# A change to a kernel

A Trainium2 kernel in raw Bass. Each change is traced through the code before it is run; then its result is given, and at the end why.

## The inputs

From the reference program:

~~~python
kernel_name = 'mk_lm_tower_d1_tok_ids1024_r4_02018a'
~~~

The reference program's inputs, by name, type and shape:

~~~text
x: int32 [2, 1024]
L0_tok_W: float32 [50257, 256]
L0_attn_Wqkv_w: float32 [768, 256]
L0_attn_Wqkv_b: float32 [768]
L0_attn_out_w: float32 [256, 256]
L0_attn_out_b: float32 [256]
L0_ffn_w1: float32 [8, 256, 1024]
L0_ffn_w2: float32 [8, 1024, 256]
~~~

## The kernel

This version passes the check below. Parts that the changes do not touch are left out, as marked.

~~~python
from contextlib import ExitStack
import concourse.bass as bass
from concourse import mybir
ACT = mybir.ActivationFunctionType
ALU = mybir.AluOpType
AX = mybir.AxisListType
F32 = mybir.dt.float32
BF16 = mybir.dt.bfloat16
I32 = mybir.dt.int32
P = 128
B = 2
S = 1024
D = 256
HD = 16
NEXP = 8
ROUNDS = 3
HG = 4
GROUPS = D // (HD * HG)
GW = HD * HG
BG = B * GROUPS
STEPS = ROUNDS * BG
TB = S // P
NT = B * TB
KS = 96
KM = 99
EPS = 1e-5
KEY_SCALE = HD ** -0.5
NEG = -10000.0
ROW_LOW = -3.0e38
NAT = []
for _i in range(TB):
    for _c in range(1 if _i < 4 else 2):
        _w = P * (_i + 1) if _i < 4 else (512 if _c == 0 else P * (_i - 3))
        _nh = 4 if _w == 128 else 2 if _w == 256 else 1
        for _h in range(0, HG, _nh):
# ... lines 36 to 53 left out
ST_RING, NAT_RING = 3, 4
PROBS = 4
ORDER = """
    B A A B A B A A B B V ctx0 V copy1 max1 B
    A B A A ctx1 B A B B V B A B A A B
    B B V V V B copy0 A B B A A A B parts0 B
    A A B V A B A B B A A B hi A B A
    B rest A V A max0 B A B A A mid B B low A
    A B A V B A B A B A B A A qt0 B A
    B B parts1 V V qt1 V B
"""
def plan_step():
    plan, a, v = [], 0, -2
    chunks = iter([("st", qd, c) for qd in range(NQ) for c in range(len(head_chunks(QUADS[qd][2])[0]))])
    for word in ORDER.split():
        if word == "A":
            plan.append(("nat", a))
            a += 1
        elif word == "B":
# ... lines 73 to 83 left out
def key_unit(n, what, *at):
    k = KEY_UNITS.index((what,) + at)
    if n == STEPS - 1 and k > KEY_UNITS.index(("max", 0)):
        k -= 1
    return 1 + len(KEY_UNITS) * n + k
def max_unit(n, T):
    if T == 0:
        return key_unit(n - 1, "max", 0) if n > 0 else 0
    return key_unit(n, "max", 1)
def exp_unit(n, qd, ci=-1):
# ... lines 94 to 124 stand in the diff
LOADS = len(PIECES_Q) + len(PIECES_K)
CWRITES = 8
QWRITES = 4
PROJ_WRITES = 48
WBASE = PROJ_WRITES // 3 * 16
def wait_alone(eng, sem, value, tally):
    eng.wait_ge(sem, value)
    eng.sem_inc(tally, 1)
class Step:
    def __init__(self, i, off):
        self.i, self.off = i, off
        self.n = 3 * i + off
        self.u = off % 3
        self.q = i + off // 3
    def row_bank(self, c):
        return (NN * self.n + c) % NAT_RING
    def add(self, d):
        return Step(self.i, self.off + d)
def over_steps(step):
    for n in range(STEPS):
        step(Step(0, n), has_ctx=n > 0, has_split=0 < n <= STEPS - BG, has_next=n < STEPS - 1)
def layer(nc, x, tok_w, wqkv, bqkv, out_w, out_b, w1, w2, out):
    with ExitStack() as ctx:
        def sb(name, shape, dt):
            return ctx.enter_context(nc.sbuf_tensor(name, shape, dt))
        def sem(name):
            return ctx.enter_context(nc.semaphore(name))
        q_d = nc.dram_tensor("q_parts", [BG, 3, 2, GW, 512], BF16, kind="Internal").ap()
        k_d = nc.dram_tensor("k_parts", [BG, 3, GW, S], BF16, kind="Internal").ap()
        v_d = nc.dram_tensor("v_rows", [BG, P, TB, GW], F32, kind="Internal").ap()
        ps = ctx.enter_context(nc.psum_tensor("ps", [P, 8, 512], F32))
        ST_BANK, NAT_BANK, PV_BANK = 0, 3, 7
        misc = ps[:, PV_BANK, :]
        h = sb("h", [P, NT, D], F32)
        xT = sb("xT", [P, 2, B * S], F32)
        wn = sb("wn", [P, 6, D], F32)
        wT = sb("wT", [P, 2, 3 * D], F32)
        own = sb("own", [P, 2, D], F32)
        woT = sb("woT", [P, 2, D], F32)
        bias_qk = sb("bias_qk", [P, 4], F32)
        bias_v = sb("bias_v", [P, D], F32)
        bias_o = sb("bias_o", [P, D], F32)
# ... lines 167 to 180 left out
        hn = sb("hn", [P, 4, D], F32)
        vt = sb("vt", [P, 2, GROUPS, 4, GW], F32)
        vin = sb("vin", [P, 3, TB, GW], F32)
        w12 = sb("w12", [P, 2, D], F32)
        work = sb("work", [P, 12288], F32)
        qst = sb("qst", [P, 3, HG * S], BF16)
        kst = sb("kst", [P, 3, HG * S], BF16)
        vst = sb("vst", [P, 3, TB, HG, 2 * HD], F32)
        mx = sb("mx", [P, HG, TB, 2], F32)
        negm = sb("negm", [P, 2, HG * 4], F32)
        mrest = sb("mrest", [P, 2, HG * 4], F32)
        msp = sb("msp", [P, 2, 3, HG * 4], BF16)
# ... lines 193 to 195 left out
        cn = sb("cn", [P, 16, 2, HD], F32)
        crest = sb("crest", [P, 16, 2, HD], F32)
        qn = sb("qn", [P, 3, 16, 2, HD], BF16)
        qT = sb("qT", [P, 3, 512], BF16)
        ctxT = sb("ctxT", [P, 512], F32)
        w1b = work[:, 0:4096].rearrange("p (u k n) -> p u k n", u=2, k=8)
        w2b = work[:, 4096:8192].rearrange("p (u k n) -> p u k n", u=2, k=8)
        w1T = work[:, 8192:12288].rearrange("p (u k n) -> p u k n", u=2, k=8)
# ... lines 204 to 214 stand in the diff
        dchain = sem("dve_chain")
        pchain = sem("pool_chain")
        bias_ready, h_biased = sem("bias_ready"), sem("h_biased")
        var_ready, std_ready = sem("var_ready"), sem("std_ready")
        hn_ready = sem("hn_ready")
        job_done, job_act, job_dve = sem("job_done"), sem("job_act"), sem("job_dve")
        x_hi, x_rest, x_mid, x_lo = sem("x_hi"), sem("x_rest"), sem("x_mid"), sem("x_lo")
        part_out = [sem(f"part_out{r}") for r in range(4)]
        vt_out = [sem(f"vt_out{r}") for r in range(2)]
        v_in = [sem(f"v_in{u}") for u in range(3)]
        v_set = sem("v_set")
        w_first = [sem(f"w_first{e}") for e in range(2)]
        w_second = [sem(f"w_second{e}") for e in range(2)]
        w1_loaded = [sem(f"w1_loaded{r}") for r in range(2)]
        w2_loaded = [sem(f"w2_loaded{r}") for r in range(2)]
        w_turned = sem("w_turned")
        w_mul, w_acc = sem("w_mul"), sem("w_acc")
# ... lines 232 to 237 stand in the diff
        mask_done, prob_used = sem("mask_done"), sem("prob_used")
        pv_copied = sem("pv_copied")
        ctx_turned, den_ready, ctx_ready = sem("ctx_turned"), sem("den_ready"), sem("ctx_ready")
        split_act, split_pool = sem("split_act"), sem("split_pool")
        q_rows = sem("q_rows")
        tail_done, tail_act, tail_dve = sem("tail_done"), sem("tail_act"), sem("tail_dve")
        e_var, e_std = sem("e_var"), sem("e_std")
        e_hn = sem("e_hn")
        pool_tally = sem("pool_tally")
        stored = sem("stored")
        jobs = [("wqkv", kc, half) for kc in range(2) for half in range(2)] + [("wo", 0, 0)]
# ... lines 249 to 257 stand in the diff
            if kind == "turn" and a == 0:
                return 0
            return c + 1 if kind == "qk" and a == 0 and c < 3 else None
        by_dve = [j[0] == "v" for j in jobs]
        def copied(e, k):
            if by_dve[k]:
                e.wait_ge(job_dve, sum(by_dve[:k + 1]))
            else:
                e.wait_ge(job_act, k + 1 - sum(by_dve[:k + 1]))
        def tail_read(e, u):
            if TAIL_BY_ACT[u]:
                e.wait_ge(tail_act, sum(TAIL_BY_ACT[:u + 1]))
            else:
                e.wait_ge(tail_dve, u + 1 - sum(TAIL_BY_ACT[:u + 1]))
# ... lines 272 to 276 left out
            eng.dma_start(w2b[:, e % 2], w2[e].rearrange("(p k) m -> p k m", k=8)).then_inc(landed, 16)
        block = ctx.enter_context(nc.Block())
        @block.sync
        def _(sp):
            sp.dma_start(idx_row[:], x.rearrange("b (k p) -> (b k) p", p=P)).then_inc(in_x, 16)
            sp.dma_start(bias_row[:], bqkv[0:2 * D].rearrange("(m p) -> m p", p=P)).then_inc(in_x, 16)
            for m in range(4):
                for g in range(2):
# ... lines 285 to 292 stand in the diff
                b, half = n // 2, n % 2
                for m in range(4):
                    x_n = 4 * n + m
                    sp.wait_ge(x_lo, x_n + 1)
                    for g in range(2):
                        at = GROUPS * b + 2 * (m % 2) + g
# ... lines 299 to 304 stand in the diff
                sp.dma_start(dst, vt[:, n % 2].rearrange("p g j f -> p g (j f)")).then_inc(vt_out[n % 2], 16)
# ... lines 306 to 311 stand in the diff
                at = s.n % BG
                for k, (pq, pk) in enumerate(zip(PIECES_Q, PIECES_K)):
# ... lines 314 to 319 stand in the diff
                             v_d[at].rearrange("s j f -> s (j f)")).then_inc(v_in[s.u], 16)
            def max_to_stack(s, T):
                sp.wait_ge(key_used, max_unit(s.n, T) + 1)
                for a in range(3):
                    dst = qst[KS + a:KS + a + 1, s.u, 2048 * T:2048 * (T + 1)].rearrange("p (r t) -> p r t", t=P)
                    sp.dma_start(dst, mrow[16 * a:16 * a + 16, T, :]).then_inc(max_in[T], 16)
            def context_out(s):
                sp.wait_ge(ctx_turned, s.n - (STEPS - BG) + 1)
                b, g = s.n % BG // GROUPS, s.n % GROUPS
                for a in range(HG):
                    for T in range(2):
                        row = GW * (g % 2) + HD * a
                        col = S * b + 512 * T
                        sp.dma_start(xT[row:row + HD, g // 2, col:col + 512],
                                     ctxT[32 * a + HD * T:32 * a + HD * (T + 1), :]).then_inc(scratch[s.u], 16)
            def step(s, has_ctx, has_split, has_next, has_load=True):
                max_to_stack(s, 1)
                if has_load:
                    if has_ctx:
# ... lines 339 to 344 stand in the diff
                    c = s.add(-1)
                    at = c.n % BG
                    if not has_split:
                        sp.wait_ge(scratch[c.u], WBASE + 16 * CWRITES * c.q)
                        context_out(c)
                if has_split:
                    sp.wait_ge(q_rows, 2 * c.n + 4)
                    for a in range(HG):
                        sp.dma_start(q_d[at].rearrange("x T (d h) t -> h (T d) x t", h=HG)[a],
                                     qT[32 * a:32 * a + 32]).then_inc(scratch[c.u], 16)
                    sp.sem_inc(scratch[c.u], 16 * (CWRITES - QWRITES))
# ... lines 356 to 374 stand in the diff
                             h[:, 2 * a:2 * a + 2, :]).then_inc(stored, 16)
            sp.wait_ge(stored, 16 * NT // 2)
        @block.gpsimd
        def _(pool):
            count = [0]
            def link(ins):
                count[0] += 1
                ins.then_inc(pchain, 1)
                pool.wait_ge(pchain, count[0])
# ... lines 384 to 414 left out
            for e in range(4, NEXP):
                load_w1(e)
                load_w2(e - 1)
            load_w2(NEXP - 1)
            def bias_h(k):
                if k == 0:
                    pool.wait_ge(hn_ready, 4)
                    pool.wait_ge(in_b, 16 * 2)
                pool.tensor_tensor(h[:, 2 * k:2 * k + 2, :], h[:, 2 * k:2 * k + 2, :],
                                   bias_o[:].unsqueeze(1).broadcast_to([P, 2, D]), ALU.add).then_inc(h_biased, 1)
# ... lines 425 to 436 left out
            def spread_values(s):
# ... lines 438 to 440 left out
                pool.tensor_copy(vst[:, s.u, :, :, 0:HD], vin[:, s.u].rearrange("p j (h d) -> p j h d", d=HD)).then_inc(v_set, 1)
            def step(s, has_ctx, has_split, has_next):
                c = s.add(-1)
                for what, *at in PLAN:
                    if what == "copy" and at[0] == 0 and has_next:
                        spread_values(s.add(1))
                    if what == "parts" and has_next:
                        split_max(s.add(1), at[0])
                    if what == "st" and QUADS[at[0]][4] and at[1] == len(head_chunks(QUADS[at[0]][2])[0]) - 1:
# ... lines 450 to 452 left out
                        v = prob[:, qd % PROBS, 0:HG * pitch].rearrange("p (h c) -> p h c", c=pitch)[:, :, 0:P]
                        pool.affine_select(out=v, in_=v, compare_op=ALU.is_ge, fill=0.0, base=0,
                                           pattern=[[0, HG], [1, P]], channel_multiplier=-1).then_inc(mask_done, 1)
                    if what == "rest" and has_split:
                        wait_alone(pool, split_act, 2 * c.n + 1, pool_tally)
                        pool.tensor_tensor(crest[:], cn[:], qn[:, 0], ALU.subtract).then_inc(split_pool, 1)
                    if what == "low" and has_split:
                        wait_alone(pool, split_act, 2 * c.n + 2, pool_tally)
                        wait_alone(pool, q_rows, 2 * c.n + 2, pool_tally)
                        pool.tensor_tensor(qn[:, 2], crest[:], qn[:, 1], ALU.subtract).then_inc(split_pool, 1)
            spread_values(Step(0, 0))
            split_max(Step(0, 0), 0)
            pool.wait_ge(max_split, 4)
            for r in range(4):
                pool.wait_ge(part_out[r], 16 * 8)
            pool.memset(kst[KS:KM, 2, :], 1.0).then_inc(ones_set, 1)
            pool.wait_ge(ones_set, 3)
            split_max(Step(0, 0), 1)
            for n in range(STEPS):
                step(Step(0, n), has_ctx=n > 0, has_split=0 < n <= STEPS - BG, has_next=n < STEPS - 1)
                if 1 <= n <= NT // 2:
# ... lines 474 to 482 stand in the diff
                act.wait_ge(x_rest, x_n + 1)
                act.copy(parts[x_n % 4][:, 1, :], rs[:, x_n % 2, :]).then_inc(x_mid, 1)
            act.wait_ge(bias_ready, 1)
            x_n = 0
            for k, (kind, a, c) in enumerate(jobs):
                n = norm_ahead(kind, a, c)
                if n is not None:
                    act.wait_ge(var_ready, n + 1)
                    act.activation(std[:, 4 * n:4 * n + 4], var[:, 4 * n:4 * n + 4],
                                   ACT.Sqrt).then_inc(std_ready, 1)
                if not by_dve[k]:
                    act.wait_ge(job_done, k + 1)
                    bank = ps[:, k % RING, :]
                    if kind == "qk":
# ... lines 497 to 500 left out
                    elif kind == "wqkv":
                        w = 512 if c == 0 else 256
                        act.copy(wT[:, a, 512 * c:512 * c + w], bank[:, 0:w]).then_inc(job_act, 1)
                    elif kind == "wo":
                        act.copy(woT[:].rearrange("p k n -> p (k n)"), bank).then_inc(job_act, 1)
                    else:
                        act.copy(xT[:, :, 256 * a:256 * a + 256],
                                 bank.rearrange("p (k n) -> p k n", k=2)).then_inc(job_act, 1)
                if kind == "qk":
# ... lines 510 to 512 left out
                    act.copy(parts[x_n % 4][:, 0, :], xs[:, x_n % 3, :]).then_inc(x_hi, 1)
# ... lines 514 to 516 left out
                if kind == "v" and a % 2 == 0:
                    make_mid(x_n - 1)
            def tail_roots(n, count):
                act.wait_ge(e_var, n + count)
                act.activation(std[:, 4 * n:4 * (n + count)], var[:, 4 * n:4 * (n + count)],
                               ACT.Sqrt).then_inc(e_std, count)
            def copy_max(s, T):
# ... lines 524 to 527 left out
                act.copy(mrow[:, T, :], ps[0:48, ST_BANK + unit % ST_RING, :].bitcast(BF16)[:, 0:P]).then_inc(key_used, 1)
            def exps(s, qd, ci):
# ... lines 530 to 535 left out
                src = ps[:, ST_BANK + unit % ST_RING, 0:n * w].rearrange("p (h c) -> p h c", c=w)
                first = chunks[ci][0] * pitch
                dst = prob[:, qd % PROBS, first:first + n * pitch].rearrange("p (h c) -> p h c", c=pitch)[:, :, 0:w]
                act.activation(dst, src, ACT.Exp).then_inc(key_used, 1)
            def step(s, has_ctx, has_split, has_next):
                c = s.add(-1)
                for what, *at in PLAN:
                    if what == "st":
                        exps(s, *at)
                    if what == "hi" and has_split:
                        act.wait_ge(ctx_ready, 2 * c.n + 2)
                        act.wait_ge(q_rows, 2 * c.n + 1)
                        act.copy(qn[:, 0], cn[:]).then_inc(split_act, 1)
                    if what == "mid" and has_split:
                        act.wait_ge(split_pool, 2 * c.n + 1)
                        act.copy(qn[:, 1], crest[:]).then_inc(split_act, 1)
                    if what == "max" and at[0] == 0 and has_next:
# ... lines 553 to 569 stand in the diff
            def link(ins):
                count[0] += 1
                ins.then_inc(dchain, 1)
                dve.wait_ge(dchain, count[0])
            def norm_stats(n, ready):
                for k in range(4 * n, 4 * n + 4):
                    last = dve.bn_stats(stats[:, k, :], h[:, k, :])
                link(last)
                for k in range(4 * n, 4 * n + 4):
# ... lines 579 to 581 left out
            def normalise(n, root, dst):
                dve.wait_ge(root, n + 1)
                link(dve.reciprocal(rstd[:, 4 * n:4 * n + 4], std[:, 4 * n:4 * n + 4]))
                for k in range(4 * n, 4 * n + 4):
                    last = dve.tensor_scalar(dst[:, k % dst.shape[1], :], h[:, k, :], mv[:, k, 0:1], rstd[:, k:k + 1],
                                             ALU.subtract, ALU.mult)
                return last
            dve.sem_inc(q_rows, 2)
            dve.wait_ge(in_x, 32)
            dve.tensor_copy(idx_f[:], idx_row[:]).then_inc(rows_ready, 1)
            dve.tensor_copy(bias_p[:].rearrange("m (g d h) -> m g d h", d=HD, h=HG),
                            bias_row[:].rearrange("m (g h d) -> m g d h", h=HG, d=HD)).then_inc(rows_ready, 1)
            dve.wait_ge(rows_turned, 1)
            dve.tensor_copy(idx[:], misc[:, 0:NT]).then_inc(idx_ready, 1)
# ... lines 596 to 603 stand in the diff
                    dve.wait_ge(x_lo, x_n - 1)
                dve.tensor_tensor(rs[:, x_n % 2, :], xs[:, x_n % 3, :], parts[x_n % 4][:, 0, :],
                                  ALU.subtract).then_inc(x_rest, 1)
            def make_low(x_n):
                dve.wait_ge(x_mid, x_n + 1)
                dve.tensor_tensor(parts[x_n % 4][:, 2, :], rs[:, x_n % 2, :], parts[x_n % 4][:, 1, :],
                                  ALU.subtract).then_inc(x_lo, 1)
            def turn_w(e, part):
                r = e % 2
                if part == 0:
                    if e < 2:
                        dve.wait_ge(w_first[e], 64)
                    else:
                        dve.wait_ge(w1_loaded[r], 64 * (e // 2))
                        dve.wait_ge(w_mul, e - 1)
                flat = w1b[:, r].rearrange("p b n -> p (b n)")
                for k in range(2 * part, 2 * part + 2):
                    last = dve.transpose(w1T[:, r, k, :], flat[:, k::8])
                last.then_inc(w_turned, 1)
            def row_max(s, c):
                i, half, heads, k0, w, diag = NAT[c]
# ... lines 625 to 627 left out
                src = ps[:, NAT_BANK + s.row_bank(c), 0:w * len(heads)].rearrange("p (h c) -> p h c", c=w)
                dve.tensor_reduce(mx[:, heads[0]:heads[-1] + 1, i, half], src, AX.X, ALU.max).then_inc(nat_used, 1)
            def finish_max(s, T):
# ... lines 631 to 633 left out
                dve.tensor_reduce(negm[:, T].rearrange("p (h i) -> p h i", h=HG), mx[:, :, 4 * T:4 * T + 4, :],
                                  AX.X, ALU.max, negate=True).then_inc(max_neg, 1)
            def first_rows(units):
                for c in units:
                    row_max(Step(0, 0), c)
                    if c in (NAT_HALF - 1, NN - 1):
                        finish_max(Step(0, 0), c // (NN - 1))
            for part in range(4):
                turn_w(0, part)
            x_n = 0
            for k, (kind, a, c) in enumerate(jobs):
                n = norm_ahead(kind, a, c)
                if n is not None:
                    dve.wait_ge(gathered[n], 64)
                    norm_stats(n, var_ready)
# ... lines 649 to 657 stand in the diff
                        make_low(x_n - 1)
                    x_n += 1
                if kind == "v":
                    if a % 2 == 0:
                        make_low(x_n - 1)
                    dve.wait_ge(job_done, k + 1)
                    for r in range(2):
                        blk = 2 * a + r
                        if blk % 4 == 0 and c >= 2:
                            dve.wait_ge(vt_out[c % 2], 16 * (c // 2))
                        last = dve.tensor_tensor(
                            vt[:, c % 2, :, blk % 4, :],
                            ps[:, k % RING, 256 * r:256 * r + 256].rearrange("p (g f) -> p g f", g=GROUPS),
                            bias_v[:].rearrange("p (g f) -> p g f", g=GROUPS), ALU.add)
                    last.then_inc(job_dve, 1)
                for e, part in front_turns(k):
                    turn_w(e, part)
                first_rows(front_nat(k))
            dve.wait_ge(w_mul, NEXP)
            for m in range(2):
                dve.tensor_copy(w12[:, m, :], ps[:, W_BANK[m], 0:D]).then_inc(w_acc, 1)
            first_rows(range(FRONT_NATS, NN))
            def turn_context(s, T):
                dve.wait_ge(prob_used, NQ * s.n + (4 if T == 0 else NQ))
                if not (isinstance(s.n, int) and s.n == 0):
                    dve.wait_ge(ctx_ready, 2 * s.n)
                dve.transpose(cT[:, T].rearrange("p k c -> p (k c)"), ps[:, PV_BANK, :]).then_inc(pv_copied, 1)
            def divide(s, T, split):
                dve.wait_ge(pv_copied, 2 * s.n + T + 1)
                dve.reciprocal(rden[:, T], cT[:, T, :, HD]).then_inc(den_ready, 1)
                dve.wait_ge(den_ready, 2 * s.n + T + 1)
                if T == 0 and split:
                    dve.wait_ge(q_rows, 2 * s.n + 2)
                elif T == 0:
                    dve.wait_ge(q_rows, 2 * (STEPS - BG) + 2)
                    if not (isinstance(s.n, int) and s.n == STEPS - BG):
                        dve.wait_ge(ctx_turned, s.n - (STEPS - BG))
                dve.tensor_tensor(cn[:, :, T, :], cT[:, T, :, 0:HD], rden[:, T].unsqueeze(2).broadcast_to([P, 16, HD]),
                                  ALU.mult).then_inc(ctx_ready, 1)
            def turn_parts(s, lo):
# ... lines 698 to 700 left out
                    return
                dve.wait_ge(split_act, 2 * s.n + 2)
                p = s.add(-1)
                dve.wait_ge(scratch[p.u], WBASE + 16 * CWRITES * (p.q + 1))
                dve.transpose(qT[:, 0:2].rearrange("p a t -> p (a t)"),
                              qn[:, 0:2].rearrange("p a k T d -> p (a k T d)")).then_inc(q_rows, 1)
            def turn_last(s):
                dve.wait_ge(ctx_ready, 2 * s.n + 2)
# ... lines 709 to 714 stand in the diff
                    return
                bank = ps[:, TAIL_BANK[u], :].rearrange("p (k n) -> p k n", k=2)
                dve.wait_ge(tail_done, u + 1)
                dve.tensor_tensor(h[:, 2 * a:2 * a + 2, :], h[:, 2 * a:2 * a + 2, :], bank, ALU.add).then_inc(tail_dve, 1)
                if kind == "out":
                    tail_read(dve, u)
                    for k in range(2 * a, 2 * a + 2):
                        last = dve.bn_stats(stats[:, k, :], h[:, k, :])
# ... lines 723 to 725 left out
                    link(last)
                    if a % 2 == 1:
                        n = a // 2
                        dve.tensor_scalar_add(var[:, 4 * n:4 * n + 4], mv[:, 4 * n:4 * n + 4, 1], EPS).then_inc(e_var, 1)
            def tail_norm(n):
                normalise(n, e_std, hn2).then_inc(e_hn, 1)
            def step(s, has_ctx, has_split, has_next):
                for what, *at in PLAN:
# ... lines 734 to 739 stand in the diff
                        row_max(s.add(1), at[0])
                        if at[0] in (NAT_HALF - 1, NN - 1):
                            finish_max(s.add(1), at[0] // (NN - 1))
                    if what == "copy" and (at[0] == 0 or has_ctx):
                        turn_context(s if at[0] == 0 else s.add(-1), at[0])
                    if what == "ctx" and has_ctx:
# ... lines 746 to 765 stand in the diff
            pe.wait_ge(rows_ready, 2)
            pe.transpose(misc[:, 0:NT], idx_f[:], identf[0:NT, 0:NT])
            pe.transpose(misc[:, NT:NT + 4], bias_p[:], identf[0:4, 0:4]).then_inc(rows_turned, 1)
            def mul_w(e, part):
                r = e % 2
                if part == 0:
                    if e < 2:
                        pe.wait_ge(w_second[r], 16)
                    else:
                        pe.wait_ge(w2_loaded[r], 16 * (e // 2))
                pe.wait_ge(w_turned, 4 * e + part + 1)
                for k in range(2 * part, 2 * part + 2):
                    for m in range(2):
                        last = pe.matmul(ps[:, W_BANK[m], 0:D], w1T[:, r, k, m * P:(m + 1) * P],
                                         w2b[:, r, k, :], start=(e == 0 and k == 0), stop=(e == NEXP - 1 and k == 7))
                if part == 3:
                    last.then_inc(w_mul, 1)
            def row_scores(s, c):
                i, half, heads, k0, w, diag = NAT[c]
                if not (isinstance(s.n, int) and NN * s.n + c < NAT_RING):
                    pe.wait_ge(nat_used, NN * s.n + c - NAT_RING + 1)
                for x_h, a in enumerate(heads):
                    q0 = 2048 * (i // 4) + 512 * a + P * (i % 4)
                    o = ps[:, NAT_BANK + s.row_bank(c), x_h * w:(x_h + 1) * w]
                    last = pe.matmul(o, qst[0:KS, s.u, q0:q0 + P],
                                     kst[0:KS, s.u, S * a + k0:S * a + k0 + w], start=True, stop=not diag)
# ... lines 792 to 794 left out
            def key_scores(s, qd, ci):
# ... lines 796 to 802 left out
                for x_h, a in enumerate(chunks[ci]):
                    t0 = 2048 * T + 512 * a + off
                    last = pe.matmul(ps[:, ST_BANK + unit % ST_RING, x_h * w:(x_h + 1) * w],
                                     kst[0:KM, s.u, S * a + P * j:S * a + P * (j + 1)],
                                     qst[0:KM, s.u, t0:t0 + w], start=True, stop=True)
                last.then_inc(key_ready, 1)
            def values(s, qd):
# ... lines 810 to 818 left out
                for a in range(HG):
                    last = pe.matmul(ps[32 * a:32 * a + 32, PV_BANK, off:off + w], vst[:, s.u, j, a, :],
                                     prob[:, qd % PROBS, a * pitch:a * pitch + w], start=(j == 0), stop=(j == 4 * T + 3))
                last.then_inc(prob_used, 1)
            def turn_max(s, T):
# ... lines 824 to 827 left out
                pe.transpose(ps[0:48, ST_BANK + unit % ST_RING, :].bitcast(BF16)[:, 0:P],
                             msp[:, T].rearrange("p a r -> p (a r)"), identb[:]).then_inc(key_ready, 1)
            def tail_unit(u):
                kind, a = TAIL[u]
                bank = ps[:, TAIL_BANK[u], :]
                before = [v for v in range(u) if TAIL_BANK[v] == TAIL_BANK[u]]
                if before:
                    tail_read(pe, before[-1])
                elif u < TAIL_FIRST:
                    pe.wait_ge(nat_used, NN * STEPS)
                if kind == "norm":
                    pe.wait_ge(e_hn, a // 2 + 1)
                    for kc in range(2):
                        for r in range(2):
                            last = pe.transpose(bank[:, 256 * kc + P * r:256 * kc + P * (r + 1)],
                                                hn2[:, 2 * a + r, kc * P:(kc + 1) * P], identf[:])
                else:
# ... lines 845 to 852 stand in the diff
                        for kc in range(2):
                            last = pe.matmul(bank[:, D * r:D * (r + 1)], xT[:, kc, k * P:(k + 1) * P], w[:, kc, :],
                                             start=(kc == 0), stop=(kc == 1))
                last.then_inc(tail_done, 1)
            def step(s, has_ctx, has_split, has_next):
                nxt, c = s.add(1), s.add(-1)
                if s.n == 2:
                    pe.wait_ge(ones_set, 3)
                for what, *at in PLAN:
                    if what == "nat" and not has_next and at[0] in TAIL_AT:
                        tail_unit(TAIL_AT[at[0]])
                    if what == "nat" and has_next:
# ... lines 865 to 867 left out
                    if what == "st":
                        key_scores(s, *at)
                    if what == "pv" and (at[0] >= 0 or has_ctx):
                        values(*((s, at[0]) if at[0] >= 0 else (c, NQ + at[0])))
                    if what == "max" and at[0] == 0 and has_next:
                        turn_max(nxt, 0)
                    if what == "max" and at[0] == 1:
                        turn_max(s, 1)
            pe.wait_ge(consts, 4)
            for k, (kind, a, c) in enumerate(jobs):
                if k >= RING:
# ... lines 879 to 889 stand in the diff
                                                own[:, o, kc * P:(kc + 1) * P], identf[:])
                elif kind == "turn":
                    pe.wait_ge(hn_ready, a // 2 + 1)
                    for kc in range(2):
                        for r in range(2):
                            last = pe.transpose(bank[:, 256 * kc + P * r:256 * kc + P * (r + 1)],
                                                hn[:, (2 * a + r) % 4, kc * P:(kc + 1) * P], identf[:])
                elif kind == "qk":
                    copied(pe, max(j for j in range(k) if jobs[j][0] == "turn" and jobs[j][1] <= 2 * c + 1))
                    for kc in range(2):
                        last = pe.matmul(bank, wT[:, kc, a * P:(a + 1) * P], xT[:, kc, 512 * c:512 * c + 512],
                                         start=(kc == 0), stop=(kc == 1))
                else:
                    for r in range(2):
                        blk = 2 * a + r
                        for kc in range(2):
                            last = pe.matmul(bank[:, 256 * r:256 * r + 256], xT[:, kc, blk * P:(blk + 1) * P],
                                             wT[:, kc, 2 * D:3 * D], start=(kc == 0), stop=(kc == 1))
                last.then_inc(job_done, 1)
                if k == MUL_LEAD - 1:
                    pe.wait_ge(bias_ready, 1)
                    for part in range(4):
                        mul_w(0, part)
                for e, part in front_muls(k):
                    mul_w(e, part)
                for u in front_nat(k):
                    if u == 0:
                        pe.wait_ge(stack_in[0], 16 * LOADS)
                    row_scores(Step(0, 0), u)
            for c in range(FRONT_NATS, NN):
                if c == FRONT_MAX:
                    for k in range(len(jobs) - RING, len(jobs)):
                        copied(pe, k)
                    turn_max(Step(0, 0), 0)
                row_scores(Step(0, 0), c)
# ... lines 925 to 927 left out
            last_step = Step(0, STEPS - 1)
            values(last_step, NQ - 2)
            values(last_step, NQ - 1)
            for u in range(TAIL_FIRST, len(TAIL)):
                tail_unit(u)
def kernel(**inputs):
# ... lines 934 to 940 left out
    for name in names:
        a = np.ascontiguousarray(inputs[name])
        arrays[f"in_{name}"] = a
        args.append(nc.dram_tensor(f"in_{name}", a.shape, mybir.dt.from_np(a.dtype), kind="ExternalInput").ap())
    args.append(nc.dram_tensor("out", (B, S, D), F32, kind="ExternalOutput").ap())
    layer(nc, *args)
    return run_bass_kernel_spmd(nc, [arrays], core_ids=[0]).results[0]["out"]
~~~

## The check

Each version is built for the chip and then run in the instruction-level simulator with its race detector on. The run must end, and the outputs must be finite and agree with the reference within bounds. A version can fail by a data race, a semaphore race, a deadlock, NaN or inf, wrong values, a read of memory that it has not written, or a refusal by the build. The simulator fills memory that was never written with NaN and refuses most reads of bytes that still belong to an earlier tile.

## Change 1, to the kernel above

~~~diff
--- before.py
+++ after.py
@@ -94,31 +94,33 @@
     return key_unit(n, "st", qd, ci % len(head_chunks(QUADS[qd][2])[0]))
 NAT_HALF = sum(c[0] < 4 for c in NAT)
 MUL_LEAD = 5
-EARLY_JOBS, EARLY_PARTS = 18, 9
+HOLD, EARLY_JOBS, EARLY_PARTS = 4, 18, 10
 NAT_FROM, NAT_PER = 22, 3
 def parts_by(p):
     if p < EARLY_JOBS:
-        return (p + 1) * EARLY_PARTS // EARLY_JOBS
+        return max(0, p + 1 - HOLD) * EARLY_PARTS // (EARLY_JOBS - HOLD)
     late = 4 * (NEXP - 1) - EARLY_PARTS
     return EARLY_PARTS + (p + 1 - EARLY_JOBS) * late // (32 - EARLY_JOBS)
 def front_muls(k):
     p = k - MUL_LEAD
     return [divmod(4 + x, 4) for x in range(parts_by(p - 1), parts_by(p))] if p >= 0 else []
 def front_turns(k):
-    return [(e + 1, part) for e, part in front_muls(k) if e + 1 < NEXP]
+    first = [(1, part) for part in range(4) if k - MUL_LEAD == 2 + part // 2]
+    return first + [(e + 1, part) for e, part in front_muls(k) if e + 1 < NEXP]
 def front_nat(k):
     p = k - MUL_LEAD - NAT_FROM
     return range(NAT_PER * p, NAT_PER * (p + 1)) if p >= 0 else ()
 FRONT_JOBS = MUL_LEAD + 32
 FRONT_NATS = NAT_PER * (FRONT_JOBS - MUL_LEAD - NAT_FROM)
 FRONT_MAX = FRONT_NATS + 5
-TAIL = [("out", a) for a in range(4)]
-TAIL_AT = dict(zip((14, 19, 24, 29), range(len(TAIL))))
+TAIL = [("out", 0), ("out", 1), ("out", 2), ("out", 3), ("norm", 0), ("norm", 1), ("norm", 2), ("norm", 3),
+        ("out", 4), ("out", 5)]
+TAIL_AT = dict(zip((1, 4, 7, 10, 23, 25, 27, 29, 32, 35), range(len(TAIL))))
+ROOTS_AT, NORMS_AT = 17, (19, 21)
 TAIL_FIRST = len(TAIL)
-TAIL += [("norm", 0), ("norm", 1), ("norm", 2), ("norm", 3), ("ffn", 0), ("out", 4), ("out", 5),
-         ("ffn", 1), ("out", 6), ("out", 7), ("ffn", 2), ("ffn", 3),
-         ("norm", 4), ("norm", 5), ("ffn", 4), ("ffn", 5), ("norm", 6), ("norm", 7), ("ffn", 6), ("ffn", 7)]
-TAIL_BANK = [3 + u % 3 if u < TAIL_FIRST else (3, 4, 5, 0, 1, 2)[(u - TAIL_FIRST) % 6] for u in range(len(TAIL))]
+TAIL += [("ffn", 0), ("ffn", 1), ("ffn", 2), ("norm", 4), ("norm", 5), ("ffn", 3), ("out", 6), ("out", 7),
+         ("ffn", 4), ("ffn", 5), ("norm", 6), ("norm", 7), ("ffn", 6), ("ffn", 7)]
+TAIL_BANK = [3 + u % 4 if u < TAIL_FIRST else (3, 4, 5, 6, 0, 1, 2)[(u - TAIL_FIRST) % 7] for u in range(len(TAIL))]
 TAIL_BY_ACT = [kind == "norm" for u, (kind, _) in enumerate(TAIL)]
 PIECES_Q = (0, 1, 2, 0, 1, 0)
 PIECES_K = (0, 0, 0, 1, 1, 2)
@@ -204,11 +206,12 @@
         prob = work[:, 0:2048 * PROBS].rearrange("p (s c) -> p s c", s=PROBS)
         cx = work[:, 8192:12288].rearrange("p (k c) -> p k c", k=NT)
         hn2 = cx
+        ctx_last = crest[:].rearrange("p k T d -> p (k T d)")
         xs = sb("xs", [P, 3, 512], F32)
         rs = cT[:].rearrange("p r k c -> p r (k c)")
         parts = [t[:, 2, 1536 * r:1536 * (r + 1)].rearrange("p (a n) -> p a n", a=3)
                  for t in (qst, kst) for r in range(2)]
-        in_x, in_w, in_b = sem("in_x"), sem("in_w"), sem("in_b")
+        in_x, in_w, in_v, in_b = sem("in_x"), sem("in_w"), sem("in_v"), sem("in_b")
         consts, ones_set = sem("consts"), sem("ones_set")
         rows_ready, rows_turned, idx_ready = sem("rows_ready"), sem("rows_turned"), sem("idx_ready")
         gathered = [sem(f"gathered{n}") for n in range(4)]
@@ -232,6 +235,7 @@
         stack_in = [sem(f"stack_in{u}") for u in range(3)]
         max_in = [sem(f"max_in{T}") for T in range(2)]
         scratch = [sem(f"scratch{u}") for u in range(3)]
+        last_ctx = [sem(f"last_ctx{T}") for T in range(2)]
         nat_ready, nat_used = sem("nat_ready"), sem("nat_used")
         max_neg, max_split = sem("max_neg"), sem("max_split")
         key_ready, key_used = sem("key_ready"), sem("key_used")
@@ -249,9 +253,9 @@
         jobs += [("turn", 0, 0), ("turn", 1, 0)]
         for n in range(4):
             jobs += [("qk", m, n) for m in range(4)]
+            jobs += [("v", 2 * n, n), ("v", 2 * n + 1, n)]
             if n < 3:
                 jobs += [("turn", 2 * n + 2, 0), ("turn", 2 * n + 3, 0)]
-            jobs += [("v", 2 * n, n), ("v", 2 * n + 1, n)]
         RING = 2
         W_BANK = (PV_BANK, 2)
         def norm_ahead(kind, a, c):
@@ -285,8 +289,6 @@
                     row = m * P + g * GW
                     sp.dma_start(wn[g * GW:(g + 1) * GW, m, :],
                                  wqkv[row:row + GW, :].rearrange("(h d) c -> d h c", h=HG)).then_inc(in_w, 16)
-            sp.dma_start(wn[:, 4:6, :], wqkv[2 * D:3 * D, :].rearrange("(m p) c -> p m c", p=P)).then_inc(in_w, 16)
-            sp.dma_start(own[:], out_w.rearrange("(m p) c -> p m c", p=P)).then_inc(in_w, 16)
             sp.dma_start(bias_v[:], bqkv[2 * D:3 * D].partition_broadcast(P)).then_inc(in_b, 16)
             sp.dma_start(bias_o[:], out_b.partition_broadcast(P)).then_inc(in_b, 16)
             def parts_out(n):
@@ -299,6 +301,8 @@
                         dst = q_d[at, :, half] if m < 2 else k_d[at, :, :, 512 * half:512 * half + 512]
                         sp.dma_start(dst.rearrange("a r t -> r a t"),
                                      parts[x_n % 4][g * GW:(g + 1) * GW]).then_inc(part_out[x_n % 4], 16)
+            def values_out(n):
+                b, half = n // 2, n % 2
                 sp.wait_ge(job_dve, 2 * n + 2)
                 at = GROUPS * b
                 dst = v_d[at:at + GROUPS, :, 4 * half:4 * half + 4, :].rearrange("g s j f -> s g (j f)")
@@ -306,6 +310,7 @@
             def parts_landed(b):
                 for r in range(4):
                     sp.wait_ge(part_out[r], 16 * 4 * (b + 1))
+            def values_landed(b):
                 for r in range(2):
                     sp.wait_ge(vt_out[r], 16 * (b + 1))
             def load(s):
@@ -314,6 +319,8 @@
                     rows = slice(k * HD, (k + 1) * HD)
                     sp.dma_start(qst[rows, s.u, :].rearrange("p (T c) -> p T c", T=2), q_d[at, pq].rearrange("T (d h) t -> d T (h t)", h=HG)).then_inc(stack_in[s.u], 16)
                     sp.dma_start(kst[rows, s.u, :], k_d[at, pk].rearrange("(d h) t -> d (h t)", h=HG)).then_inc(stack_in[s.u], 16)
+            def load_values(s):
+                at = s.n % BG
                 if s.n > 2:
                     sp.wait_ge(v_set, s.n - 2)
                 sp.dma_start(vin[:, s.u].rearrange("p j f -> p (j f)"),
@@ -339,6 +346,7 @@
                         sp.wait_ge(prob_used, NQ * s.n)
                         sp.wait_ge(scratch[s.u], WBASE + 16 * CWRITES * (s.q - 1))
                     load(s.add(2))
+                    load_values(s.add(2))
                 if has_next:
                     max_to_stack(s.add(1), 0)
                 if has_ctx:
@@ -356,19 +364,35 @@
             for u in range(3):
                 sp.sem_inc(scratch[u], WBASE)
             parts_out(0)
+            values_out(0)
             parts_out(1)
             parts_landed(0)
             load(Step(0, 0))
+            values_out(1)
             parts_out(2)
             load(Step(0, 1))
+            values_landed(0)
+            load_values(Step(0, 0))
+            load_values(Step(0, 1))
+            values_out(2)
             parts_out(3)
+            values_out(3)
             parts_landed(1)
+            values_landed(1)
             max_to_stack(Step(0, 0), 0)
             for n in range(STEPS):
                 step(Step(0, n), has_ctx=n > 0, has_split=0 < n <= STEPS - BG, has_next=n < STEPS - 1,
                      has_load=n < STEPS - 2)
-            sp.wait_ge(scratch[(STEPS - 1) % 3], WBASE + 16 * CWRITES * ((STEPS - 1) // 3))
-            context_out(Step(0, STEPS - 1))
+            def last_out(T):
+                sp.wait_ge(ctx_turned, BG + T)
+                src = ctxT if T == 0 else ctx_last
+                for a in range(HG):
+                    row = GW * ((GROUPS - 1) % 2) + HD * a
+                    col = S * (B - 1) + 512 * T
+                    sp.dma_start(xT[row:row + HD, (GROUPS - 1) // 2, col:col + 512],
+                                 src[32 * a + HD * T:32 * a + HD * (T + 1), :]).then_inc(last_ctx[T], 16)
+            last_out(0)
+            last_out(1)
             for a in range(NT // 2):
                 tail_read(sp, TAIL.index(("ffn", a)))
                 sp.dma_start(out.rearrange("b (j p) d -> p (b j) d", p=P)[:, 2 * a:2 * a + 2, :],
@@ -474,9 +498,11 @@
                     bias_h(n - 1)
         @block.scalar
         def _(act):
+            act.dma_start(wn[:, 4:6, :], wqkv[2 * D:3 * D, :].rearrange("(m p) c -> p m c", p=P)).then_inc(in_v, 16)
+            act.dma_start(own[:], out_w.rearrange("(m p) c -> p m c", p=P)).then_inc(in_v, 16)
             load_first(act, 0, w_first[0])
-            act.wait_ge(in_w, 16 * 10)
             load_second(act, 0, w_second[0])
+            act.wait_ge(in_w, 16 * 8)
             load_first(act, 1, w_first[1])
             load_second(act, 1, w_second[1])
             def make_mid(x_n):
@@ -553,17 +579,24 @@
                         copy_max(s.add(1), 0)
                     if what == "max" and at[0] == 1:
                         copy_max(s, 1)
+                    if what == "nat" and not has_next:
+                        if at[0] == ROOTS_AT:
+                            tail_roots(0, 2)
+                        if at[0] in TAIL_AT:
+                            tail_copy(TAIL_AT[at[0]])
+            def tail_copy(u):
+                kind, a = TAIL[u]
+                if TAIL_BY_ACT[u]:
+                    act.wait_ge(tail_done, u + 1)
+                    act.copy(xT[:, :, 256 * a:256 * a + 256],
+                             ps[:, TAIL_BANK[u], :].rearrange("p (k n) -> p k n", k=2)).then_inc(tail_act, 1)
             copy_max(Step(0, 0), 0)
             over_steps(step)
-            tail_roots(0, 2)
             for u in range(TAIL_FIRST, len(TAIL)):
                 kind, a = TAIL[u]
                 if (kind, a) in (("norm", 4), ("norm", 6)):
                     tail_roots(a // 2, 1)
-                if TAIL_BY_ACT[u]:
-                    act.wait_ge(tail_done, u + 1)
-                    act.copy(xT[:, :, 256 * a:256 * a + 256],
-                             ps[:, TAIL_BANK[u], :].rearrange("p (k n) -> p k n", k=2)).then_inc(tail_act, 1)
+                tail_copy(u)
         @block.vector
         def _(dve):
             count = [0]
@@ -596,8 +629,6 @@
             link(dve.tensor_copy(bias_qk[:, 0:2], misc[:, NT:NT + 2]))
             dve.tensor_scalar(bias_qk[:, 2:4], misc[:, NT + 2:NT + 4], KEY_SCALE, None, ALU.mult).then_inc(bias_ready, 1)
             link(dve.memset(mx[:], ROW_LOW))
-            dve.wait_ge(in_w, 16 * 10)
-            dve.wait_ge(in_b, 16 * 2)
             def make_rest(x_n):
                 dve.wait_ge(x_hi, x_n + 1)
                 if x_n >= 2:
@@ -649,9 +680,6 @@
                     if n >= 1:
                         dve.wait_ge(job_done, jobs.index(("turn", 2 * n - 1, 0)) + 1)
                     normalise(n, std_ready, hn).then_inc(hn_ready, 1)
-                if kind == "turn" and a == 0:
-                    for part in range(4):
-                        turn_w(1, part)
                 if kind == "qk":
                     make_rest(x_n)
                     if a >= 1:
@@ -709,6 +737,13 @@
                 p = s.add(-1)
                 dve.wait_ge(scratch[p.u], WBASE + 16 * CWRITES * (p.q + 1))
                 dve.transpose(ctxT[:], cn[:].rearrange("p k T d -> p (k T d)")).then_inc(ctx_turned, 1)
+            def turn_half(s, T):
+                dve.wait_ge(ctx_ready, 2 * s.n + T + 1)
+                if T == 0:
+                    p = s.add(-1)
+                    dve.wait_ge(scratch[p.u], WBASE + 16 * CWRITES * (p.q + 1))
+                dst = ctxT[:] if T == 0 else ctx_last
+                dve.transpose(dst, cn[:].rearrange("p k T d -> p (k T d)")).then_inc(ctx_turned, 1)
             def tail_unit(u):
                 kind, a = TAIL[u]
                 if TAIL_BY_ACT[u]:
@@ -734,6 +769,8 @@
                     if what == "nat" and not has_next:
                         if at[0] == 0:
                             dve.wait_ge(h_biased, NT // 2)
+                        if at[0] in NORMS_AT:
+                            tail_norm(NORMS_AT.index(at[0]))
                         if at[0] in TAIL_AT:
                             tail_unit(TAIL_AT[at[0]])
                     if what == "nat" and has_next:
@@ -746,20 +783,23 @@
                         divide(s.add(-1), at[0], has_split)
                     if what == "qt" and has_split:
                         turn_parts(s.add(-1), at[0])
-                    if what == "qt" and at[0] == 0 and has_ctx and not has_split:
+                    if what == "qt" and at[0] == 0 and has_ctx and not has_split and has_next:
                         turn_last(s.add(-1))
+                    if what == "ctx" and at[0] == 1 and not has_next:
+                        turn_last(s.add(-1))
+                    if what == "hi" and not has_next:
+                        divide(s, 0, False)
+                        turn_half(s, 0)
             over_steps(step)
             last_step = Step(0, STEPS - 1)
-            divide(last_step, 0, False)
-            tail_norm(0)
             turn_context(last_step, 1)
             divide(last_step, 1, False)
-            turn_last(last_step)
-            tail_norm(1)
+            turn_half(last_step, 1)
+            tail_norm(2)
             for u in range(TAIL_FIRST, len(TAIL)):
                 tail_unit(u)
-                if TAIL[u] in (("out", 5), ("out", 7)):
-                    tail_norm(TAIL[u][1] // 2)
+                if TAIL[u] == ("ffn", 4):
+                    tail_norm(3)
         @block.tensor
         def _(pe):
             pe.wait_ge(consts, 1)
@@ -845,8 +885,10 @@
                     if kind == "ffn":
                         tail_read(pe, TAIL.index(("norm", a)))
                     else:
-                        for u, count in enumerate((7, 7, 6) if a < 4 else (8, 8, 8)):
+                        for u, count in enumerate((7, 7, 6) if a < 4 else (8, 8, 7)):
                             pe.wait_ge(scratch[u], WBASE + 16 * CWRITES * count)
+                        if a >= 4:
+                            pe.wait_ge(last_ctx[a // 2 - 2], 16 * HG)
                     w = woT if kind == "out" else w12
                     for r in range(2):
                         k = 2 * a + r
@@ -879,11 +921,13 @@
                     copied(pe, k - RING)
                 bank = ps[:, k % RING, :]
                 if kind == "wqkv":
-                    pe.wait_ge(in_w, 16 * 10)
+                    pe.wait_ge(in_w, 16 * 8)
+                    if c == 1:
+                        pe.wait_ge(in_v, 16 * 2)
                     for x_m, m in enumerate(range(4 * c, 4 * c + (4 if c == 0 else 2))):
                         last = pe.transpose(bank[:, x_m * P:(x_m + 1) * P], wn[:, m, a * P:(a + 1) * P], identf[:])
                 elif kind == "wo":
-                    pe.wait_ge(in_w, 16 * 10)
+                    pe.wait_ge(in_v, 16 * 2)
                     for kc in range(2):
                         for o in range(2):
                             last = pe.transpose(bank[:, (2 * kc + o) * P:(2 * kc + o + 1) * P],
~~~

### Trace

1. The hunks in order, without judgement.
- Constants: `HOLD`, `EARLY_PARTS` 10, `parts_by`, `front_turns`; `TAIL`, `TAIL_AT`, `ROOTS_AT`, `NORMS_AT`, `TAIL_BANK` (ring of four, then seven).
- `ctx_last` as a view of `crest`; new semaphores `in_v`, `last_ctx`.
- `jobs`: the two "v" jobs of a round move ahead of the next "turn" jobs.
- SP: the loads of `wn[:, 4:6]` and `own` leave; `parts_out`, `parts_landed` and `load` are split into query/key and value halves; the last context goes out by `last_out`.
- ACT: issues the two moved loads on `in_v`; its `in_w` wait becomes 128; `tail_copy` and roots enter the last step.
- DVE: the waits `in_w` 160 and `in_b` 32 are removed, and `turn_w(1, ...)` moves to `front_turns`; `turn_half` is added, and tail norms move.
- PE: waits of 128 on `in_w`, 32 on `in_v`; tail scratch counts and `last_ctx`.

2. Weight loads. SP still issues 4 × 2 = 8 increments of 16 on `in_w`, so 128 is the full total. ACT issues two on `in_v`, total 32. PE reads `wn[:, 0:4]` when c == 0 after `in_w` 128, reads `wn[:, 4:6]` when c == 1 after `in_v` 32, and reads `own` after `in_v` 32. Every moved byte has a full-count wait before its reader.

3. Schedule of weight parts. p=3 gives 0; p=4 gives 1·10//14 = 0; p=5 gives 1; p=17 gives 10; p=31 gives 10 + 14·18//14 = 28. All 28 parts for experts 1 to 7 are covered. Expert 1 is turned at k=7 (parts 0, 1) and k=8 (parts 2, 3). `mul_w(1, 0)` comes at k=10 and waits `w_turned` 5, already reachable. `turn_w(2, 0)` at k=10 waits `w_mul` 1, given by `mul_w(0, 3)` at k=4. Neither side waits on a later item of the other.

4. Waits removed from DVE: who needs them? DVE never reads `wn` or `own` in the printed lines, so the `in_w` wait guards nothing of its own. The `in_b` wait is different. SP writes `sp.dma_start(bias_v[:], ...).then_inc(in_b, 16)` and `bias_o` likewise, full total 32. DVE reads `bias_v[:].rearrange("p (g f) -> p g f", g=GROUPS)` in each "v" job.

5. Does another wait on DVE order that read? The jobs run: wqkv 0–3, wo 4, turn 5–6, qk 7–10, v 11–12. At k=11 (a=0) DVE does `make_low(3)`, waiting `x_mid` 4, then `dve.wait_ge(job_done, 12)`, then the add. `vt_out` is waited only for c >= 2. No `in_b` wait occurs there, and the diff adds none.

6. Could the order arrive through another engine? PE reaches job 11 after `consts`, `rows_ready`, `in_w`, `in_v`, `hn_ready`, `bias_ready`, `w_second`, `w_turned` and ring copies; none is raised by the bias DMAs. ACT waits `in_w` 128, raised by DMAs issued before the bias ones, and `in_v`, from its own queue. The printed Pool code waits `in_b` inside `bias_h(0)`, after `hn_ready` 4. That value comes from normalising round 3, well after job 11, and the resulting `h_biased` is waited by DVE only in the last step. Pool too late, then.

7. Could queue order on SP help? SP issues `bias_v` after the `wn` pieces, and DVE waits on no later SP transfer before job 11. The Trainium skill's DMA page says that completion is not FIFO per issuing engine, and that only the full completion count shows that data has landed. The `in_x` loads that DVE did wait for are earlier still. So nothing printed separates the DMA's write of `bias_v` from the DVE read at k=11. Some ACT lines around the qk copies and some Pool setup lines are left out; the verdict rests on the printed waits.

8. Value-path split. `values_out(n)` waits `job_dve` 2n+2, which counts the v jobs of round n under the new job order too. `load_values(Step(0, 0))` follows `values_landed(0)`, 16 on each of both `vt_out`; later ones follow `values_landed(1)`. `vin` reuse keeps the `v_set` wait. This path closes.

9. Last step, contexts. STEPS = 24, BG = 8. `turn_last` serves c = 16..22, raising `ctx_turned` to 7; `turn_half(23, 0)` makes 8 and `turn_half(23, 1)` 9, matching `BG + T` and a source fully turned. `turn_half` T=0 waits `scratch[1]` at 8 counts, so context 22 has left `ctxT`. `crest` last served the split of c = 15, so `ctx_last` is free. PE's 8, 8, 7 counts cover n = 0..22 (u2: 2..20), with `last_ctx` for 23.

10. Last step, cycles. "hi" falls after nat 23, and (out, 4) sits at nat 32, so `last_ctx[0]` is asked for after DVE can have supplied it. Roots at nat 17 need `e_var` 2, from out 0–3 at nats 1, 4, 7, 10. NN = 38, so index 35 exists. No cycle is visible.

11. Tail banks. Bank 6 is the fourth NAT bank, and units 0–3 wait `nat_used` at NN·STEPS before taking 3–6. Unit 10 takes bank 3 after reading back unit 8. Banks 0–2 come into use at unit 14, after `values(last_step, ...)`, which consumes the last exponentials; the exact wait is in left-out lines.

12. Weighing. Steps 2, 3 and 8 to 10 close. Step 5 leaves one access open: the `bias_v` read in the first "v" job against its load, unordered on any schedule in the printed lines, even where the bytes happen to have landed. The race detector is expected to report it at job 11, long before the tail. The missing order is the certain fault.

Verdict before the run: it fails with a data race (chance of passing: 8 in 100).

### Result

The version failed with a data race.

~~~text
RaceCondition: Single-core race (core 0)
READ(bias_v) without proper synchronization with prior op WRITE(bias_v) that updates in_b to 16, but this READ only waited on in_b >= 0. The prior op is SDMA packets on HWDGE queue of SP (qSPDynamicHW) engines 0,1,2,3,4,5,6,7,8,9,10,11,12,13,14,15 (#10 on engine 0).
Prior Instruction I-62 :  SP DMACopy out=[dt.float32@bias_v_set:[[256, 128], [1, 256]]] in=[dt.float32@in_L0_attn_Wqkv_b_set+512:[[0, 128], [1, 256]]] queue=qSPDynamicHW mode=Copy oob_is_err=True cce_op=AluOpType.bypass single_packet=False ant_dge_precooked=True  update:S[in_b]+=16
Current Instruction I-4944 : DVE TensorTensor wait:S[job_done]>=12 out=[dt.float32@vt_set:[[2048, 128], [256, 4], [1, 64]]] in=[dt.float32@ps_set+512:[[4096, 128], [1, 256]], dt.float32@bias_v_set:[[256, 128], [1, 256]]] op=AluOpType.add 
~~~

## Trying a fix

Step 5 found it: I-4944 is the DVE add after `job_done` 12, job k = 11. I-62 is SP's `bias_v` load, raising `in_b` to 16. The repair needs the full 32, since two loads share `in_b`, and belongs at the first "v" job.

~~~diff
--- before.py
+++ after.py
@@ -689,4 +689,6 @@
                     if a % 2 == 0:
                         make_low(x_n - 1)
+                    if a == 0:
+                        dve.wait_ge(in_b, 16 * 2)
                     dve.wait_ge(job_done, k + 1)
                     for r in range(2):
~~~

DVE now waits for both bias loads before its first read of `bias_v`, and later reads follow in its own program. SP issues these loads before its first wait in `parts_out`, so no cycle arises. The `in_w` wait stays removed, as DVE reads no weight in the printed lines. The remaining risk is a second fault in the reordered front or in the last step, where `crest` and `cn` are reused; steps 8 to 10 found none. Chance of passing: 85 in 100.

The patched version passed the check.

The run confirms that DVE's wait for both bias loads, ahead of the first "v" job, leaves no fault for the check to report; the patched version was not run on a chip. The patch cures the fault and keeps the change, giving up only the bias part of DVE's earlier freedom. The forecast says "DVE reads no weight in the printed lines", but `turn_w` reads `w1b`; DVE reads none loaded under `in_w`.

## Why change 1 failed

The deciding rule, which the message applies, is that a read must be ordered after the DMA that wrote the bytes, for example by a wait on that DMA's semaphore, either the reader's own or one that reaches it through another engine. Before the change, `dve.wait_ge(in_b, 16 * 2)` in DVE's set-up protected every "v" job's add. On a chip (not run) the add could read stale bias: the Trainium skill's DMA page says that only the full completion count shows the data has landed.

The trace in hindsight. The forecast before the first run was right. Steps 4 to 7 decided it: the lost `in_b` wait, the first "v" job, and no other route through PE, ACT, Pool or SP order. The message settles the doubt in step 7 about left-out lines.

Step 10 has one false count: "hi" does not fall "after nat 23". Sixteen A words follow it in `ORDER`, and `NAT` has 38 entries, so the last nat before it is 21. Its conclusion stands, because nat 32 is still later. Step 6 says that ACT waits `in_v`; the printed ACT code only raises it, and PE waits on it. Its conclusion stands, because `in_v` does not come from the bias loads. Step 8 says that the value loads after the first follow `values_landed(1)`; `load_values(Step(0, 1))` follows only `values_landed(0)`, which is enough because that step belongs to batch 0. Step 11 rested partly on left-out lines. The patched version passed, so the check found nothing against the closed steps.

To carry over. When a start-up wait on a DMA semaphore is removed to let an engine begin sooner, list every later access to the buffers the semaphore covers, by that engine or by an engine that was ordered through it. For each, find a remaining wait on the full count that comes before it, directly or through another engine.
